# A change to a kernel

A Trainium2 kernel in raw Bass. Each change is traced through the code before it is run; then its result is given, and at the end why.

## The inputs

From the reference program:

~~~python
kernel_name = 'mk_xattn_ffn_d4_seqx_r4_b090d6'
~~~

The reference program's inputs, by name, type and shape:

~~~text
x: float32 [2, 1024, 256]
ctx_1024: float32 [2, 77, 256]
fside_Bx16xSxS2_0: float32 [2, 16, 1024, 77]
mask_Bx1xS2_ik0: int32 [2, 1, 77]
mask_Bx1xSxS2_bf0: bool [2, 1, 1024, 77]
L0_xattn_Wq: float32 [1024, 256]
L0_xattn_bq: float32 [1024]
L0_xattn_Wk: float32 [1024, 256]
L0_xattn_bk: float32 [1024]
L0_xattn_Wv: float32 [1024, 256]
L0_xattn_bv: float32 [1024]
L0_xattn_Wo: float32 [256, 1024]
L0_xattn_bo: float32 [256]
L0_ffn_W_in: float32 [256, 1024]
L0_ffn_b_in: float32 [1024]
L0_ffn_W_out: float32 [1024, 256]
L0_ffn_b_out: float32 [256]
L1_xattn_Wq: float32 [256, 256]
L1_xattn_Wk: float32 [256, 256]
L1_xattn_Wv: float32 [256, 256]
L1_xattn_Wo: float32 [256, 256]
L1_xattn_W1: float32 [1024, 256]
L1_xattn_b1: float32 [1024]
L1_xattn_W2: float32 [256, 1024]
L1_xattn_b2: float32 [256]
L1_xattn_g1: float32 [256]
L1_xattn_be1: float32 [256]
L1_xattn_g2: float32 [256]
L1_xattn_be2: float32 [256]
L1_ffn_ln1_g: float32 [256]
L1_ffn_ln1_b: float32 [256]
L1_ffn_w_qkv: float32 [256, 768]
L1_ffn_b_qkv: float32 [768]
L1_ffn_w_o: float32 [256, 256]
L1_ffn_b_o: float32 [256]
L1_ffn_ln2_g: float32 [256]
L1_ffn_ln2_b: float32 [256]
L1_ffn_gate_w: float32 [256, 8]
L1_ffn_gate_b: float32 [8]
L1_ffn_W1: float32 [8, 256, 1024]
L1_ffn_b1: float32 [8, 1024]
L1_ffn_W2: float32 [8, 1024, 256]
L1_ffn_b2: float32 [8, 256]
L2_ffn_Wg: float32 [256, 8]
L2_ffn_bg: float32 [8]
L2_ffn_W1: float32 [8, 256, 1024]
L2_ffn_b1: float32 [8, 1024]
L2_ffn_W2: float32 [8, 1024, 256]
L2_ffn_b2: float32 [8, 256]
L3_xattn_wq: float32 [256, 256]
L3_xattn_bq: float32 [256]
L3_xattn_wk: float32 [256, 256]
L3_xattn_bk: float32 [256]
L3_xattn_wv: float32 [256, 256]
L3_xattn_bv: float32 [256]
L3_xattn_wo: float32 [256, 256]
L3_xattn_bo: float32 [256]
L3_ffn_Wr: float32 [256, 8]
L3_ffn_br: float32 [8]
L3_ffn_W1: float32 [8, 256, 1024]
L3_ffn_W2: float32 [8, 1024, 256]
~~~

## The kernel

This version passes the check below. Parts that the changes do not touch are left out, as marked.

~~~python
from contextlib import ExitStack, nullcontext
import concourse.bass as bass
from concourse import mybir
ALU = mybir.AluOpType
ACT = mybir.ActivationFunctionType
F32 = mybir.dt.float32
BF16 = mybir.dt.bfloat16
F16 = mybir.dt.float16
I32 = mybir.dt.int32
U8 = mybir.dt.uint8
AX = mybir.AxisListType.X
P = 128
BATCH, SEQ, D = 2, 1024, 256
TOK = BATCH * SEQ
NT = TOK // P
KD = D // P
KEYS = 77
MAIN = 64
REST = KEYS - MAIN
HEADS, DK = 16, 16
FF = 1024
FB = FF // P
EXPERTS = 8
CH = 512
NCH = TOK // CH
ROW = D + EXPERTS
PLACES = (EXPERTS * NT + 2) * P
RING = 4
EPS = 1e-5
NEG = -1e9
SEM_RANGES = (range(130, 175), range(175, 220))
LONG_SEMS = 220
EXPERT_BASE = 98272
ROUND = 12582912.0
class Core:
    def __init__(self, nc, ctx, dram):
        self.nc, self.dram = nc, dram
        sb = lambda name, shape, dt=F32: ctx.enter_context(nc.sbuf_tensor(name, shape, dt))
        self.x = sb("x_resid", [P, NT, D])
        self.rows = sb("x_norm", [P, NT, ROW])
        self.xn = self.rows[:, :, 0:D]
        self.xnT = sb("x_normT", [P, KD, TOK])
        self.ctxT = sb("ctxT_sb", [P, KD, BATCH * KEYS])
        self.ident = sb("ident", [P, P])
        self.stats, self.moments, self.rstd = sb("stats", [P, NT, 6]), sb("moments", [P, NT, 2]), sb("rstd", [P, NT])
        self.half = sb("minus_half", [P, 1])
        self.ps = ctx.enter_context(nc.psum_tensor("banks", [P, 8, CH], F32))
        self.side, self.taken, self.long = 0, 0, LONG_SEMS
        self.arrivals = {}
        self.expert_in = [self.lasting_semaphore(f"expert_in{v}") for v in range(4)]
        self.stream_stored, self.stores = self.lasting_semaphore("stream_stored"), 0
        self.reloaded, self.reloads = [self.lasting_semaphore(f"reloaded{g}") for g in range(NCH)], 0
    def lasting_semaphore(self, name):
        self.long += 1
        return self.nc.alloc_semaphore(name=name, num=self.long - 1)
    def arrival_counter(self, name):
        if name not in self.arrivals:
            self.arrivals[name] = [self.lasting_semaphore(f"{name}_in"), 0]
        return self.arrivals[name]
    def keep_busy(self, pe, bank, times):
        for _ in range(times):
            pe.matmul(self.ps[:, bank, 0:2 * P], self.ident[:], self.ident[:].unsqueeze(1).broadcast_to([P, 2, P]), start=True, stop=True)
    def store_stream(self, sp, stream, g):
        own = slice(4 * g, 4 * g + 4)
        sp.dma_start(stream.rearrange("(t p) d -> p t d", p=P)[:, own], self.x[:, own]).then_inc(self.stream_stored, 16)
        self.stores += 16
    def semaphore(self, ctx, name):
        s = self.nc.alloc_semaphore(name=name, num=SEM_RANGES[self.side][self.taken])
# ... lines 69 to 78 stand in the diff
    nc, dram = core.nc, core.dram
    core.inputs_in = core.lasting_semaphore("inputs_in")
    nc.sync.dma_start(core.x[:], dram["x"].rearrange("b (t p) d -> p (b t) d", p=P)).then_inc(core.inputs_in, 16)
    nc.sync.dma_start(core.ident[:], dram["identity"]).then_inc(core.inputs_in, 16)
    nc.sync.dma_start(core.ctxT[:], dram["ctxT"].rearrange("(k p) n -> p k n", p=P)).then_inc(core.inputs_in, 16)
class Loads:
    def __init__(self, core, ctx, name, counter=None):
        self.core, self.ctx, self.name = core, ctx, name
        self.counter, self.total, self.target = core.arrival_counter(counter or name), 0, None
        self.arrived = self.counter[0]
        self.at = {}
    def place(self, n, shape, dt=F32):
        self.at[n] = self.ctx.enter_context(self.core.nc.sbuf_tensor(f"{self.name}_{n}", shape, dt))
        self.total += 16
    def place_at(self, n, ap):
        self.at[n] = ap
        self.total += 16
    def fetch(self, eng, n, source):
        if self.target is None:
            self.counter[1] += self.total
            self.target = self.counter[1]
        eng.dma_start(self.at[n][:], source).then_inc(self.arrived, 16)
    def wait(self, eng):
        eng.wait_ge(self.arrived, self.target)
    def __getitem__(self, n):
        return self.at[n]
def layer_norm(core, name, src, dst, dstT=None, affineT=None, gain=None, shift=None, first=False, fetch=None, arrivals=None):
    nc = core.nc
    with ExitStack() as ctx:
        sb = lambda n, shape, dt=F32: ctx.enter_context(nc.sbuf_tensor(f"{name}_{n}", shape, dt))
        sem = lambda n: core.semaphore(ctx, f"{name}_{n}")
        stats, moments = sb("stats", [P, NT, 6]), sb("moments", [P, NT, 2])
        std, rstd = sb("std", [P, NT]), sb("rstd", [P, NT])
        stats_done, moments_done, std_done, rstd_done = sem("stats"), sem("moments"), sem("std"), sem("rstd")
        tile_normed, transposed, evacuated, gains_in = sem("normed"), sem("transposed"), sem("evac"), sem("gains")
        affine_done = sem("affine")
        if affineT is not None:
            gT, sT = affineT["gain"], affineT["shift"]
        if gain is not None:
            g_bc, s_bc = sb("gain", [P, D]), sb("shift", [P, D])
        block = core.stage(ctx)
        @block.sync
        def _(sp):
            if fetch is not None:
                fetch(sp)
            if gain is not None:
                sp.dma_start(g_bc[:], bcast(gain, P)).then_inc(gains_in, 16)
                sp.dma_start(s_bc[:], bcast(shift, P)).then_inc(gains_in, 16)
                sp.wait_ge(gains_in, 32)
        def evacuate(eng, is_act, g, k):
            out, in_ = dstT[:, k, g * CH:(g + 1) * CH], core.ps[:, 2 * g + k, :]
            if affineT is not None:
                if is_act:
                    return eng.activation(out, in_, ACT.Identity, bias=sT[:, k:k + 1], scale=gT[:, k:k + 1])
                return eng.tensor_scalar(out, in_, gT[:, k:k + 1], sT[:, k:k + 1], ALU.mult, ALU.add)
            return eng.copy(out, in_) if is_act else eng.tensor_copy(out, in_)
        @block.vector
        def _(dve):
            if first:
                dve.wait_ge(core.inputs_in, 48)
            for t in range(NT):
                if arrivals is not None and t % 4 == 0:
                    dve.wait_ge(arrivals[t // 4], 16 * core.reloads)
                dve.bn_stats(stats[:, t, :], src[:, t, :]).then_inc(stats_done, 1)
            for t in range(NT):
                dve.wait_ge(stats_done, t + 1)
                dve.bn_aggr(moments[:, t, :], stats[:, t, :]).then_inc(moments_done, 1)
            dve.wait_ge(moments_done, NT)
# ... lines 147 to 187 left out
def transpose_tokens(core, name, src, dstT):
    nc = core.nc
    with ExitStack() as ctx:
        transposed = core.semaphore(ctx, f"{name}_transposed")
        evacuated = core.semaphore(ctx, f"{name}_evac")
        block = core.stage(ctx)
# ... lines 194 to 211 left out
class RoutingConstants:
    def __init__(self, core, ctx):
        self.core, self.dram, self.loads = core, core.dram, Loads(core, ctx, "route")
        sb = lambda n, shape, dt=F32: ctx.enter_context(core.nc.sbuf_tensor(f"route_{n}", shape, dt))
# ... lines 216 to 219 left out
        self.ones, self.before, self.lanes = sb("ones", [P, P], BF16), sb("before_b", [P, P], BF16), sb("lanes", [P, P], F16)
# ... lines 221 to 223 left out
    def place_passing(self, ctx):
        sb = lambda n, shape: ctx.enter_context(self.core.nc.sbuf_tensor(f"route_{n}", shape, F32))
        self.loads.place_at("before", sb("before", [P, P]))
# ... lines 227 to 242 left out
        pool.tensor_copy(self.before[:], self.loads["before"][:]).then_inc(made, 1)
# ... lines 244 to 253 left out
class RoutedParams:
    def __init__(self, core, ctx, name, counter, gate_w, gate_b, b1=None, b2=None, affine=None):
        self.core, self.name, self.loads = core, name, Loads(core, ctx, f"{name}p", counter)
# ... lines 257 to 265 left out
        if b2 is not None:
            place("b2", [P, EXPERTS * D // P])
            sb = lambda n, shape, dt: ctx.enter_context(core.nc.sbuf_tensor(f"{name}_{n}", shape, dt))
# ... lines 269 to 302 left out
class Experts:
    def __init__(self, core, name, layer, w1, w2):
        self.core, self.name, self.w1_from, self.w2_from, self.base = core, name, w1, w2, 64 * layer
# ... lines 306 to 309 left out
    def keep(self, ctx, until):
        more = until - self.kept
        ctx.enter_context(self.core.nc.sbuf_tensor(f"{self.name}_kept{until}", [P, more, 2, KD * FF], F32, side="right"))
# ... lines 313 to 341 left out
class QuantisedWeights:
    def __init__(self, core, ctx):
        self.dram = core.dram
        sb = lambda n, shape, dt=F32: ctx.enter_context(core.nc.sbuf_tensor(f"qw_{n}", shape, dt))
# ... lines 346 to 359 left out
def query_softmax_attention(core, w, quant, route):
# ... lines 361 to 363 left out
    with ExitStack() as ctx:
        sb = lambda n, shape, dt=F32: ctx.enter_context(nc.sbuf_tensor(f"a0_{n}", shape, dt))
        sem = lambda n: core.semaphore(ctx, f"a0_{n}")
# ... lines 367 to 380 left out
        block = core.stage(ctx)
# ... lines 382 to 513 left out
def quantised_ffn(core, quant, fetch):
    nc, dram, ps = core.nc, core.dram, core.ps
    x, xn, xnT = core.x, core.xn, core.xnT
    with ExitStack() as ctx:
        sb = lambda n, shape, dt=F32: ctx.enter_context(nc.sbuf_tensor(f"q_{n}", shape, dt))
        sem = lambda n: core.semaphore(ctx, f"q_{n}")
# ... lines 520 to 534 left out
        block = core.stage(ctx)
# ... lines 536 to 670 left out
    def __init__(self, core, ctx, name, counter, wqT, wkT, wvT, woT, mask=None, bq=None, bk=None, bv=None, bo=None):
# ... lines 672 to 678 left out
        place("head_of", [P, 8])
        place("rest_of", [8 * REST, 8])
        if self.biased:
            place("bq", [P, KD])
            place("bk", [P, KD])
            place("bv", [P, D])
            place("bo", [P, D])
        if mask is not None:
            place("mask", [P, NT, KEYS], U8)
    def fetch(self, sp):
        fetch = self.loads.fetch
        fetch(sp, "wk", self.wkT.rearrange("(k p) d -> p k d", p=P))
        fetch(sp, "wv", self.wvT.rearrange("(k p) d -> p k d", p=P))
        fetch(sp, "head_of", self.dram["head_of"])
        fetch(sp, "rest_of", self.dram["rest_of"])
        if self.biased:
            fetch(sp, "bk", self.bk)
            fetch(sp, "bv", bcast(self.bv, P))
            fetch(sp, "bq", self.bq)
        fetch(sp, "wq", self.wqT.rearrange("(k p) d -> p k d", p=P))
        if self.mask is not None:
            fetch(sp, "mask", self.mask.rearrange("(t p) k -> p t k", p=P))
        fetch(sp, "wo", self.woT.rearrange("(k p) d -> p k d", p=P))
        if self.biased:
            fetch(sp, "bo", bcast(self.bo, P))
    def wait(self, eng):
        self.loads.wait(eng)
    def __getitem__(self, n):
        return self.loads[n]
def headed_cross_attention(core, name, w, out, bias=None, arrivals=None, fetch=None, stream=None, experts=None, early=0):
    nc, dram, ps = core.nc, core.dram, core.ps
    x, xn, xnT = core.x, core.xn, core.xnT
    W = BATCH * KEYS
    HW = 4 * KEYS
    QUADS, QROWS = 4, 2 * DK
    with ExitStack() as ctx:
        sb = lambda n, shape, dt=F32: ctx.enter_context(nc.sbuf_tensor(f"{name}_{n}", shape, dt))
        sem = lambda n: core.semaphore(ctx, f"{name}_{n}")
        head_of, quarter_of = w["head_of"], sb("quarter_of", [P, 2])
        qT = sb("qT", [P, KD, TOK])
        kbd = sb("kbd", [P, BATCH, KD, 2, KEYS])
        ctx_main, ctx_rest = sb("ctx_main", [P, KD, BATCH, 2, MAIN]), sb("ctx_rest", [P, KD, BATCH, 8, REST])
        v_main, v_rest = sb("v_main", [P, BATCH, 8, 2, DK]), sb("v_rest", [8 * REST, BATCH, 2, 8, DK])
        rest_of = w["rest_of"]
        s = sb("s", [P, 2, HEADS, KEYS])
        mx = sb("mx", [P, 2, HEADS])
        e, halves = sb("e", [P, 2, HEADS * KEYS]), sb("halves", [P, 2, HEADS, MAIN // 2])
        main_of = lambda t: e[:, t % 2, 0:HEADS * MAIN].rearrange("p (h k) -> p h k", k=MAIN)
        rest_part = lambda t: e[:, t % 2, HEADS * MAIN:HEADS * KEYS].rearrange("p (h k) -> p h k", k=REST)
        halved, rT_sb, rsT = sem("halved"), sem("rT_sb"), sb("rsT", [P, 2, KD * P])
        pT = sb("pT", [P, 2, 10, P])
        sums, rs, oT = sb("sums", [P, 2, HEADS]), sb("rs", [P, 2, HEADS, DK]), sb("oT", [P, 2, KD, P])
        rs_one, rs_wide = sb("rs_one", [P, 2, HEADS]), sem("rs_wide")
        if bias is not None:
            bt = sb("bt", [P, 3, HEADS, KEYS])
        else:
            mt, bt = w["mask"], sb("bt", [P, NT, KEYS])
        projection_bias = w.biased
        if projection_bias:
            bqT, bkT, bv_bc = w["bq"], w["bk"], w["bv"]
        bias_in = [sem(f"bias{i}") for i in range(3)]
        q_mm, q_sb, kv_mm, kbd_done, v_sb, zeros_done, ctx_done = (
            sem("q_mm"), sem("q_sb"), sem("kv_mm"), sem("kbd"), sem("v_sb"), sem("zeros"), sem("ctx"))
        stats, moments, rstd, half = core.stats, core.moments, core.rstd, core.half
        warm = sb("warm", [P, 1])
        stats_done, moments_done, eps_done, rstd_done, normed, xT_mm, xT_act, xT_dve, biased, v_raw, v_summed, out_stats = (
            sem(n) for n in ("stats", "moments", "eps", "rstd", "normed", "xT_mm", "xT_act", "xT_dve", "biased", "v_raw", "v_summed", "out_stats"))
# ... lines 746 to 752 stand in the diff
                fetch(sp)
                for g in range(NCH):
                    sp.wait_ge(arrivals[g], 16 * core.reloads)
                for e in range(early):
                    experts.fetch(sp, e)
                for g in range(NCH):
                    sp.wait_ge(y_sb, 4 * g + 4)
                    core.store_stream(sp, stream, g)
            else:
                for t in range(NT):
                    if t == 3:
                        fetch(sp)
                    if t >= 3:
                        sp.wait_ge(s_sb, t - 2)
                    sp.dma_start(bt[:, t % 3, :, :], bias[t]).then_inc(bias_in[t % 3], 16)
        @block.gpsimd
        def _(pool):
            by_batch = core.ctxT[:].rearrange("p k (b n) -> p k b n", b=BATCH)
            for k in range(KD):
                pool.tensor_copy(ctx_main[:, k], by_batch[:, k, :, 0:MAIN].unsqueeze(2).broadcast_to([P, BATCH, 2, MAIN])).then_inc(ctx_done, 1)
                pool.tensor_copy(ctx_rest[:, k], by_batch[:, k, :, MAIN:KEYS].unsqueeze(2).broadcast_to([P, BATCH, 8, REST])).then_inc(ctx_done, 1)
            pool.memset(v_main[:], 0.0).then_inc(zeros_done, 1)
            pool.wait_ge(zeros_done, 1)
            if arrivals is not None:
                for g in range(NCH):
                    own = slice(4 * g, 4 * g + 4)
                    pool.wait_ge(moments_done, 4 * g + 4)
                    pool.tensor_scalar(rstd[:, own], moments[:, own, 1], EPS, None, ALU.add).then_inc(eps_done, 1)
                    pool.wait_ge(eps_done, g + 1)
                    pool.tensor_tensor(rstd[:, own], rstd[:, own], half[:].broadcast_to([P, 4]), ALU.pow).then_inc(rstd_done, 1)
                pool.wait_ge(rstd_done, NCH)
            w.wait(pool)
            for b in range(BATCH):
                pool.wait_ge(v_raw, 3 * b + 3)
                if b:
                    pool.wait_ge(v_sb, 3 if projection_bias else 1)
                if projection_bias:
                    for h in range(2):
                        rows = slice(h * MAIN, (h + 1) * MAIN)
                        own = v_main[rows, b, :, h, :]
                        pool.tensor_tensor(own, own, bv_bc[rows].rearrange("p (j h d) -> p j h d", h=2, d=DK)[:, :, h, :], ALU.add).then_inc(v_sb, 1)
                        pool.wait_ge(v_sb, 3 * b + h + 1)
                    own = v_rest[:, b].rearrange("p g h d -> p (g h d)")
                    pool.tensor_tensor(own, own, bv_bc[0:8 * REST], ALU.add).then_inc(v_summed, 1)
                    pool.wait_ge(v_summed, b + 1)
                own = v_rest[:, b]
                pool.tensor_tensor(own, own, rest_of[:].unsqueeze(1).unsqueeze(3).broadcast_to([8 * REST, 2, 8, DK]), ALU.mult).then_inc(v_sb, 1)
            if projection_bias:
                pool.wait_ge(normed, NT)
                pool.wait_ge(v_sb, 3 * BATCH)
                pool.tensor_tensor(out[:], out[:], w["bo"][:].unsqueeze(1).broadcast_to([P, NT, D]), ALU.add).then_inc(biased, 1)
            def below_maximum(t):
                pool.wait_ge(max_done, t + 1)
                own = s[:, t % 2, :, :]
                pool.tensor_tensor(own, own, mx[:, t % 2, :].unsqueeze(2).broadcast_to([P, HEADS, KEYS]), ALU.subtract).then_inc(s_ready, 1)
            def row_sums(t):
                pool.wait_ge(exp_done, t + 1)
                if t >= 2:
                    pool.wait_ge(sums_done, t - 1)
                h, main = halves[:, t % 2], main_of(t)
                pool.tensor_tensor(h, main[:, :, 0:MAIN // 2], main[:, :, MAIN // 2:MAIN], ALU.add).then_inc(halved, 1)
                pool.wait_ge(halved, 3 * t + 1)
                pool.tensor_tensor(h[:, :, 0:MAIN // 4], h[:, :, 0:MAIN // 4], h[:, :, MAIN // 4:MAIN // 2], ALU.add).then_inc(halved, 1)
                pool.wait_ge(halved, 3 * t + 2)
                pool.tensor_tensor(h[:, :, 0:REST], h[:, :, 0:REST], rest_part(t), ALU.add).then_inc(halved, 1)
            below_maximum(0)
            for t in range(NT):
                if t + 1 < NT:
                    below_maximum(t + 1)
                row_sums(t)
            if arrivals is not None:
                for g in range(NCH - 1):
                    own = slice(4 * g, 4 * g + 4)
                    pool.wait_ge(out_moments, 4 * g + 4)
                    pool.tensor_scalar(rstd[:, own], moments[:, own, 1], EPS, None, ALU.add).then_inc(out_eps, 1)
                    pool.wait_ge(out_eps, g + 1)
                    pool.tensor_tensor(rstd[:, own], rstd[:, own], half[:].broadcast_to([P, 4]), ALU.pow).then_inc(out_rstd, 1)
        @block.vector
        def _(dve):
            count = [0]
            def link(ins):
                count[0] += 1
                ins.then_inc(chain, 1)
                dve.wait_ge(chain, count[0])
            def block_keys():
                w.wait(dve)
                link(dve.tensor_reduce(quarter_of[:], head_of[:].rearrange("p (j h) -> p h j", h=2), AX, ALU.max))
                link(dve.tensor_scalar(quarter_of[:], quarter_of[:], DK ** -0.5, None, ALU.mult))
                dve.wait_ge(kv_mm, 1)
                for k in range(KD):
                    keys = ps[:, k, 0:W].rearrange("p (b n) -> p b n", b=BATCH)
                    for h in range(2):
                        if projection_bias:
                            dve.tensor_scalar(kbd[:, :, k, h, :], keys, bkT[:, k:k + 1], quarter_of[:, h:h + 1], ALU.add, ALU.mult).then_inc(kbd_done, 1)
                        else:
                            dve.tensor_scalar(kbd[:, :, k, h, :], keys, quarter_of[:, h:h + 1], None, ALU.mult).then_inc(kbd_done, 1)
            def limits():
                if bias is None:
                    link(dve.tensor_scalar(bt[:], mt[:], -3e38, 3e38, ALU.mult, ALU.add))
                    link(dve.scalar_tensor_tensor(bt[:], mt[:], NEG, bt[:], ALU.mult, ALU.add))
            def normed_tokens(g):
                if arrivals is not None:
                    dve.wait_ge(rstd_done, g + 1)
                for t in range(4 * g, 4 * g + 4):
                    dve.tensor_scalar(xn[:, t, :], x[:, t, :], moments[:, t, 0:1], rstd[:, t:t + 1], ALU.subtract, ALU.mult).then_inc(normed, 1)
            def tokens_turned(g):
                dve.wait_ge(xT_mm, 2 * g + 2)
                dve.tensor_copy(xnT[:, 1, g * CH:(g + 1) * CH], ps[:, 5, :]).then_inc(xT_dve, 1)
            def statistics(g):
                for t in range(4 * g, 4 * g + 4):
                    if t % 4 == 0:
                        dve.wait_ge(arrivals[g], 16 * core.reloads)
                    dve.bn_stats(stats[:, t, :], x[:, t, :]).then_inc(stats_done, 1)
                for t in range(4 * g, 4 * g + 4):
                    dve.wait_ge(stats_done, t + 1)
                    dve.bn_aggr(moments[:, t, :], stats[:, t, :]).then_inc(moments_done, 1)
            def scores(t):
                i = t % 2
                dve.wait_ge(s_mm, t + 1)
                if t >= 2:
                    dve.wait_ge(exp_done, t - 1)
                if bias is not None:
                    dve.wait_ge(bias_in[t % 3], 16 * (t // 3 + 1))
                    by_quad = lambda v: v.rearrange("p (k r h) n -> p r k (h n)", k=KD, r=QUADS)
                    ins = dve.tensor_tensor(by_quad(s[:, i, :, :]), ps[:, 0:QUADS, 0:HW].rearrange("p r (k c) -> p r k c", k=KD),
                                            by_quad(bt[:, t % 3, :, :]), ALU.add)
                else:
                    for k in range(KD):
                        half = s[:, i, 8 * k:8 * k + 8, :].rearrange("p (r h) n -> p r h n", r=QUADS)
                        raw = ps[:, 0:QUADS, k * 2 * KEYS:(k + 1) * 2 * KEYS].rearrange("p r (h n) -> p r h n", h=2)
                        ins = dve.tensor_tensor(half, raw, bt[:, t, :].unsqueeze(1).unsqueeze(1).broadcast_to([P, QUADS, 2, KEYS]), ALU.min)
                ins.then_inc(s_sb, 1)
            def maxima(t):
                dve.wait_ge(s_sb, t + 1)
                dve.tensor_reduce(mx[:, t % 2, :], s[:, t % 2, :, :], AX, ALU.max).then_inc(max_done, 1)
            def reciprocals(t):
                dve.wait_ge(halved, 3 * t + 3)
                dve.tensor_reduce(sums[:, t % 2, :], halves[:, t % 2, :, 0:MAIN // 4], AX, ALU.add).then_inc(sums_done, 1)
                dve.wait_ge(sums_done, t + 1)
                if t >= 2:
                    dve.wait_ge(rs_wide, t - 1)
                dve.reciprocal(rs_one[:, t % 2, :], sums[:, t % 2, :]).then_inc(rs_done, 1)
            def normalise(t):
                dve.wait_ge(o_mm, t + 1)
                dve.wait_ge(rT_sb, t + 1)
                if t >= 2:
                    dve.wait_ge(y_mm, t - 1)
                dve.tensor_tensor(oT[:, t % 2].rearrange("p k n -> p (k n)"), ps[:, 6, 0:KD * P], rsT[:, t % 2, :], ALU.mult).then_inc(oT_sb, 1)
# ... lines 901 to 950 left out
        def _(act):
# ... lines 952 to 980 left out
            def exponential(t):
                act.wait_ge(s_ready, t + 1)
                if t >= 2:
                    act.wait_ge(pT_mm, 3 * (t - 1))
                    act.wait_ge(halved, 3 * (t - 1))
# ... lines 986 to 1080 left out
            pe.wait_ge(kbd_done, 2 * KD)
            pe.wait_ge(v_raw, 3 * BATCH)
            scores(0)
            turn_tokens(3)
            queries(2)
            scores(1)
            queries(3)
            pe.wait_ge(q_sb, KD * NCH)
            pe.wait_ge(v_sb, (3 if projection_bias else 1) * BATCH)
            for t in range(NT):
                i = t % 2
                if t + 2 < NT:
                    scores(t + 2)
                if t:
                    turn_reciprocals(t - 1)
                pe.wait_ge(exp_done, t + 1)
                for q in range(3):
                    n = 3 * t + q
                    if n >= 2:
                        pe.wait_ge(pT_sb, n - 1)
                    for j in range(4 if q else 2):
                        if q:
                            rows, at = P, (4 * (q - 1) + j) * P
                        else:
                            rows, at = 8 * REST, HEADS * MAIN + j * 8 * REST
                        mm = pe.transpose(ps[0:rows, 4 + n % 2, j * P:(j + 1) * P], e[:, i, at:at + rows], core.ident[:])
                    mm.then_inc(pT_mm, 1)
                if t:
                    project(t - 1)
                if t:
                    pe.wait_ge(oT_sb, t)
                for g in range(KD):
                    pe.wait_ge(pT_sb, 3 * t + 2 + g)
                    for q in range(QUADS):
                        pe.matmul(ps[q * QROWS:(q + 1) * QROWS, 6, g * P:(g + 1) * P], v_main[:, t // 8, 4 * g + q].rearrange("p h d -> p (h d)"),
                                  pT[:, i, 4 * g + q, :], start=True, stop=False)
                    mm = pe.matmul(ps[:, 6, g * P:(g + 1) * P], v_rest[:, t // 8, g].rearrange("p h d -> p (h d)"), pT[0:8 * REST, i, 8 + g, :],
                                   start=False, stop=True)
                mm.then_inc(o_mm, 1)
            turn_reciprocals(NT - 1)
            project(NT - 1)
class PlainAttentionInputs:
    def __init__(self, core, ctx):
        self.dram, self.loads = core.dram, Loads(core, ctx, "a2", "a0v")
        self.loads.place("ctx", [KEYS, BATCH, D])
        self.loads.place("mask", [P, BATCH, KEYS], I32)
    def fetch(self, sp):
        self.loads.fetch(sp, "ctx", self.dram["ctx"].rearrange("b k d -> k b d"))
        self.loads.fetch(sp, "mask", bcast(self.dram["mask_ik"], P))
    def wait(self, eng):
        self.loads.wait(eng)
    def __getitem__(self, n):
        return self.loads[n]
def plain_cross_attention(core, inputs, params, stream, experts, early):
    nc, dram, ps = core.nc, core.dram, core.ps
    x, xn, xnT = core.x, core.xn, core.xnT
    with ExitStack() as ctx:
        sb = lambda n, shape, dt=F32: ctx.enter_context(nc.sbuf_tensor(f"a2_{n}", shape, dt))
        sem = lambda n: core.semaphore(ctx, f"a2_{n}")
        ctx_sb, mi = inputs["ctx"], inputs["mask"]
        mf, warm = sb("mf", [P, BATCH, KEYS]), sb("warm", [P, 1])
        s, p = sb("s", [P, NT, KEYS]), sb("p", [P, NT, KEYS])
        mx, below, sums, rs = sb("mx", [P, NT]), sb("below", [P, NT]), sb("sums", [P, NT]), sb("rs", [P, NT])
        pT = sb("pT", [KEYS, NT, P])
        shares = sb("shares", [P, 4, D])
        stats, moments, rstd, half = core.stats, core.moments, core.rstd, core.half
        b2_split, b2_moved, masked, stats_done, moments_done, eps_done, rstd_done, normed, xT_mm, xT_sb = (
# ... lines 1148 to 1154 stand in the diff
            inputs.fetch(sp)
            params.fetch(sp)
            params.store_parts(sp, b2_split, b2_moved)
            params.load_parts(sp, b2_split, b2_moved)
            for g in range(NCH):
                sp.wait_ge(core.reloaded[g], 16 * core.reloads)
            for e in range(early):
                experts.fetch(sp, e)
            for g in range(NCH):
                sp.wait_ge(joined, 3 * g + 3)
                sp.wait_ge(y_sb, g + 1)
                core.store_stream(sp, stream, g)
            sp.wait_ge(b2_moved, 32)
        @block.gpsimd
        def _(pool):
            for g in range(NCH):
                own = slice(4 * g, 4 * g + 4)
                pool.wait_ge(moments_done, 4 * g + 4)
                pool.tensor_scalar(rstd[:, own], moments[:, own, 1], EPS, None, ALU.add).then_inc(eps_done, 1)
                pool.wait_ge(eps_done, g + 1)
                pool.tensor_tensor(rstd[:, own], rstd[:, own], half[:].broadcast_to([P, 4]), ALU.pow).then_inc(rstd_done, 1)
            params.split_output_bias(pool, b2_split)
            for g in range(NCH):
                for j in range(3):
                    n = 3 * g + j
                    pool.wait_ge(share_sb, n + 1)
                    pool.tensor_tensor(x[:, 4 * g + j, :], x[:, 4 * g + j, :], shares[:, n % 4, :], ALU.add).then_inc(joined, 1)
        @block.tensor
        def _(pe):
            def turn_tokens(g):
                pe.wait_ge(normed, 4 * g + 4)
                if g:
                    pe.wait_ge(xT_sb, KD * g)
                for k in range(KD):
                    for j in range(4):
                        mm = pe.transpose(ps[:, T_BANKS[k], j * P:(j + 1) * P], xn[:, 4 * g + j, k * P:(k + 1) * P], core.ident[:])
                    mm.then_inc(xT_mm, 1)
            def scores(g):
                pe.wait_ge(xT_sb, KD * g + KD)
                if g:
                    pe.wait_ge(s_ready, g)
                for t in range(4 * g, 4 * g + 4):
                    for k in range(KD):
                        mm = pe.matmul(ps[:, S_BANK, t % 4 * KEYS:(t % 4 + 1) * KEYS], xnT[:, k, t * P:(t + 1) * P],
                                       core.ctxT[:, k, t // 8 * KEYS:(t // 8 + 1) * KEYS], start=(k == 0), stop=(k == KD - 1))
                mm.then_inc(s_mm, 1)
            def turn_shares(g):
                pe.wait_ge(exp_done, 4 * g + 4)
                if g:
                    pe.wait_ge(pT_sb, g)
                for j in range(4):
                    mm = pe.transpose(ps[0:KEYS, P_BANK, j * P:(j + 1) * P], p[:, 4 * g + j, :], core.ident[:])
                mm.then_inc(pT_mm, 1)
            def values(g):
                pe.wait_ge(pT_sb, g + 1)
                for j in range(4):
                    t = 4 * g + j
                    if g and j == 3:
                        pe.wait_ge(y_sb, g)
                    elif g:
                        pe.wait_ge(share_sb, 3 * g - 2 + j)
                    pe.matmul(ps[:, Y_BANKS[j], 0:D], pT[:, t, :], ctx_sb[:, t // 8, :], start=True, stop=True).then_inc(y_mm, 1)
            core.keep_busy(pe, T_BANKS[0], 12)
            turn_tokens(0)
            core.keep_busy(pe, Y_BANKS[0], 1)
            scores(0)
            turn_tokens(1)
            core.keep_busy(pe, Y_BANKS[0], 1)
# ... lines 1223 to 1374 left out
def feed_forward_between_norms(core, name, w, after, func):
    nc, ps = core.nc, core.ps
    x, xn, xnT = core.x, core.xn, core.xnT
    with ExitStack() as ctx:
        sb = lambda n, shape, dt=F32: ctx.enter_context(nc.sbuf_tensor(f"{name}_{n}", shape, dt))
        sem = lambda n: core.semaphore(ctx, f"{name}_{n}")
# ... lines 1381 to 1391 left out
        out_stats, out_moments, out_rstd, centred_done, x_done = sem("out_stats"), sem("out_moments"), sem("out_rstd"), sem("centred"), sem("x")
# ... lines 1393 to 1397 left out
        block = core.stage(ctx)
# ... lines 1399 to 1490 left out
        def _(pool):
# ... lines 1492 to 1505 left out
            for t in range(NT + 2):
                if t < NT:
                    inverse_deviation(t, moments, rstd, out_moments, out_eps, out_rstd)
# ... lines 1509 to 1513 left out
        def _(dve):
# ... lines 1515 to 1531 left out
            for t in range(NT + 5):
# ... lines 1533 to 1554 left out
                if has(b):
                    dve.wait_ge(out_rstd, b + 1)
# ... lines 1557 to 1580 left out
def routed_layer(core, name, kind, src, stream, func, params, route, experts, fetched, ready, last=False):
    nc, dram, ps = core.nc, core.dram, core.ps
    x, xn, xnT = core.x, core.xn, core.xnT
    table = dram["scratch_rows"][0:TOK + 1, :]
    local = kind == "threshold"
    G = {"top2": 2, "threshold": EXPERTS, "top1": 1}[kind]
    S = min(G * NT + EXPERTS, EXPERTS * NT)
    W = NT if local else S
    COLS = G * W if local else W
    with ExitStack() as ctx:
        sb = lambda n, shape, dt=F32: ctx.enter_context(nc.sbuf_tensor(f"{name}_{n}", shape, dt))
        sem = lambda n: core.semaphore(ctx, f"{name}_{n}")
        experts.keep(ctx, EXPERTS)
        slot_of = lambda e: e * -1 + (EXPERTS - 1)
        biased, affine = params.b1_from is not None, params.affine is not None
        b1_sb = params["b1"] if biased else None
        wg_sb, bg_sb, wide_gate = params["wg"], params["bg"], sb("wide_gate", [P, KD, 32])
        rank, counting, earlier = route.rank, route.counting, route.earlier
        if affine:
            g_sb, s_sb = params["gain"], params["shift"]
        moments, rstd, half = core.moments, core.rstd, core.half
        ones_b, before_b, lanes_b, tokens = route.ones, route.before, route.lanes, route.tokens
        tiles_b = route.marked_tiles[:] if local else route.tiles[:, 0:W]
        if not local:
            m1, m2, r1, e2 = (sb(n, [P, NT]) for n in ("m1", "m2", "r1", "e2"))
        chosen = sb("chosen", [P, NT + 1, EXPERTS], BF16)
        tiles_of, start, ends = sb("tiles_of", [P, EXPERTS]), sb("start", [P, EXPERTS]), sb("ends", [P, EXPERTS])
        tile_at, lane_at = sb("tile_at", [P, G, NT], F16), sb("lane_at", [P, G, NT], F16)
        ids = sb("ids", [P, COLS + 4], I32)
        ends_of, room_of = sb("ends_of", [P, 1]), sb("room_of", [P, 1])
        lf = sb("lf", [1, 1])
        expert, column, last_pair_sb = sb("expert", [1, S + 2], I32), sb("column", [1, S + 4], I32), sb("last_pair", [1, 1], I32)
        rows, rowsT = sb("rows", [P, RING, ROW]), sb("rowsT", [P, 2, KD, P])
        hT, y = sb("hT", [P, 2, FB, P]), sb("y", [P, RING, D])
        weight, row_ids, bias = sb("weight", [P, RING]), sb("row_ids", [P, 2 * RING], I32), sb("bias", [P, 2, FB])
        opened, warm = sb("opened", [P, 1]), sb("warm", [P, 1])
        early = rows[:].rearrange("p v d -> p (v d)")
        lg, picks, slot = (early[:, a * NT * EXPERTS:b * NT * EXPERTS] for a, b in ((0, 1), (1, 3), (3, 4)))
        lg, slot = (v.rearrange("p (t e) -> p t e", e=EXPERTS) for v in (lg, slot))
        picks = picks.rearrange("p (g t e) -> p g t e", g=2, e=EXPERTS)
        t1, t2 = picks[:, 0], picks[:, 1]
        place, quot, by_mask = (early[:, a:a + n] for a, n in ((512, G * NT), (640, G * NT), (768, EXPERTS * EXPERTS)))
        place, quot = (v.rearrange("p (g t) -> p g t", t=NT) for v in (place, quot))
        by_mask = by_mask.rearrange("p (a b) -> p a b", a=EXPERTS)
        by_expert = early[:, 912:912 + EXPERTS]
        turned = rowsT[:].rearrange("p u k n -> p (u k n)")
        reached = turned[0:EXPERTS - 1, 0:S + 2]
        w8 = core.rows[:, :, D:D + EXPERTS]
        halfs = lambda v: v.bitcast(F16)
        lane_hits = halfs(xnT[:, 0, :]).rearrange("p (u n t) -> p u n t", u=2, t=NT)
        lanes_wide = halfs(xnT[:, 1, 0:P * NT // 2]).rearrange("p (n t) -> p n t", t=NT)
        tiles_wide = halfs(xnT[:, 1, P * NT // 2:(P + W) * NT // 2]).rearrange("p (w t) -> p w t", t=NT)
        tile_hits = halfs(y[:].rearrange("p v d -> p (v d)"))[:, 0:G * NT * W].rearrange("p (g w t) -> p g w t", g=G, t=NT)
        tokens_at = halfs(hT[:].rearrange("p u f n -> p (u f n)"))[:, 0:G * NT * W].rearrange("p (g w t) -> p g w t", g=G, t=NT)
        w1_tile = xnT[:].rearrange("p u (k f) -> p u k f", k=KD)
        eps_done, rstd_done, tile_normed, gate_wide = sem("eps"), sem("rstd"), sem("normed"), sem("gate_wide")
        transposed, evac_act, evac_dve = sem("transposed"), sem("evac_act"), sem("evac_dve")
        stored, made, x_in = sem("stored"), sem("made"), core.reloaded
        logits_sb, logits_mm, wide, ends_known, pairs_done, where_mm, where_done = (
            sem(n) for n in ("logits_sb", "logits_mm", "wide", "ends_known", "pairs", "where_mm", "where"))
        core.reloads += not last
        experts_ready = sem("experts_ready")
        g_mm, chain, act_in, act_out, w_done, chosen_done, rank_mm = (
            sem("g_mm"), sem("chain"), sem("act_in"), sem("act_out"), sem("w"), sem("chosen"), sem("rank_mm"))
        parts_done, lanes_done, table_mm, ids_done = sem("parts"), sem("lanes"), sem("table_mm"), sem("ids")
        ids_in, ids_seen, tail_in, y_free, y_taken, acc_in = (
            sem("ids_in"), sem("ids_seen"), sem("tail"), sem("y_free"), sem("y_taken"), sem("acc_in"))
        row_free = sem("row_free")
        rT_mm, rT_sb, h_mm, hT_sb, y_mm, y_sb, w1_in = (
# ... lines 1650 to 1656 stand in the diff
        turns_before = lambda g, own: sum(((c, k) in DVE_TURNS) == own for c in range(g + 1) for k in range(KD))
        STORED = 16 * (NCH + 1)
        PAIRS = 4
        def each_pair(eng, last_pair, step, finish=None):
            with eng.Fori(0, S // 2 // PAIRS) as g:
                with eng.If(g * PAIRS <= last_pair):
                    for q in range(PAIRS):
                        step(g * PAIRS + q, q)
                    if finish is not None:
                        with eng.If(last_pair < g * PAIRS + PAIRS):
                            finish()
        def each_tile(eng, step):
            last_pair = eng.value_load(last_pair_sb[:], min_val=0, max_val=S // 2 - 1)
            def pair(i, q):
                with eng.If(i <= last_pair):
                    for u in range(2):
                        step(i * 2 + u, u, 2 * q + u, i, last_pair)
            each_pair(eng, last_pair, pair)
            return last_pair
        @block.sync
        def _(sp):
            def arrived(e):
                experts.landed(sp, e)
                sp.sem_inc(experts_ready, 1)
            for g in range(NCH):
                sp.wait_ge(tile_normed, 4 * g + 4)
                sp.dma_start(table[g * CH:(g + 1) * CH, 0:D].rearrange("(t p) d -> p t d", p=P), xn[:, 4 * g:4 * g + 4]).then_inc(stored, 16)
            for e in range(fetched):
                arrived(e)
            for v in range(2):
                sp.wait_ge(rows_in[v], 16)
            for e in range(fetched, fetched + 2):
                experts.fetch(sp, e)
            for e in range(fetched, EXPERTS):
                arrived(e)
                if e + 2 < EXPERTS:
                    experts.fetch(sp, e + 2)
            sp.wait_ge(acc_in, 1)
            if not last:
                for g in range(NCH):
                    own = slice(4 * g, 4 * g + 4)
                    sp.dma_start(x[:, own], stream.rearrange("(t p) d -> p t d", p=P)[:, own]).then_inc(x_in[g], 16)
        @block.gpsimd
        def _(pool):
            for g in range(ready, NCH):
                own = slice(4 * g, 4 * g + 4)
                pool.tensor_scalar(rstd[:, own], moments[:, own, 1], EPS, None, ALU.add).then_inc(eps_done, 1)
                pool.wait_ge(eps_done, g - ready + 1)
                pool.tensor_tensor(rstd[:, own], rstd[:, own], half[:].broadcast_to([P, 4]), ALU.pow).then_inc(rstd_done, 1)
            pool.memset(wide_gate[:], 0.0).then_inc(gate_wide, 1)
            pool.wait_ge(gate_wide, 1)
            params.wait(pool)
            pool.tensor_copy(wide_gate[:, :, 0:EXPERTS], wg_sb[:]).then_inc(gate_wide, 1)
            pool.memset(chosen[:, NT, :], 0.0).then_inc(made, 1)
            pool.tensor_copy(ids[:, COLS:COLS + 3], route.pad_id[:].broadcast_to([P, 3])).then_inc(made, 1)
            pool.dma_start(opened[:], dram["lane"]).then_inc(y_out, 16)
            pool.wait_ge(ends_known, 1)
            pool.tensor_scalar(lf[:], ends[0:1, EXPERTS - 1:EXPERTS], 0.5, -0.75, ALU.mult, ALU.add).then_inc(pairs_done, 1)
            pool.wait_ge(pairs_done, 1)
            pool.tensor_scalar(lf[:], lf[:], ROUND, ROUND, ALU.add, ALU.subtract).then_inc(pairs_done, 1)
            pool.wait_ge(pairs_done, 2)
            pool.tensor_scalar(lf[:], lf[:], 0.0, None, ALU.max).then_inc(pairs_done, 1)
            pool.wait_ge(pairs_done, 3)
            pool.tensor_copy(last_pair_sb[:], lf[:]).then_inc(pairs_done, 1)
            def gather(s, w):
                if local:
                    at = pool.value_load(column[0:1, bass.ds(s, 1)], min_val=0, max_val=COLS + 1)
# ... lines 1724 to 2077 left out
def self_attention(core, w, acc, params, stream, experts, early, kept):
# ... lines 2079 to 2081 left out
    with ExitStack() as ctx:
        sb = lambda n, shape, dt=F32: ctx.enter_context(nc.sbuf_tensor(f"sa_{n}", shape, dt))
        sem = lambda n: core.semaphore(ctx, f"sa_{n}")
# ... lines 2085 to 2106 left out
        with ExitStack() as c2:
            sb2 = lambda n, shape, dt=F32: c2.enter_context(nc.sbuf_tensor(f"sp_{n}", shape, dt))
# ... lines 2109 to 2122 left out
            block = core.stage(c2)
# ... lines 2124 to 2276 left out
        with ExitStack() as c3:
            sb3 = lambda n, shape, dt=F32: c3.enter_context(nc.sbuf_tensor(f"sh_{n}", shape, dt))
# ... lines 2279 to 2288 left out
            block = core.stage(c3)
# ... lines 2290 to 2508 left out
def token_projection(core, name, w, acc, stream):
    nc, ps = core.nc, core.ps
    with ExitStack() as ctx:
# ... lines 2512 to 2514 left out
        block = core.stage(ctx)
# ... lines 2516 to 2564 left out
        core = Core(nc, ctx, dram)
# ... lines 2566 to 2689 left out
~~~

## The check

Each version is built for the chip and then run in the instruction-level simulator with its race detector on. The run must end, and the outputs must be finite and agree with the reference within bounds. A version can fail by a data race, a semaphore race, a deadlock, NaN or inf, wrong values, a read of memory that it has not written, or a refusal by the build. The simulator fills memory that was never written with NaN and refuses most reads of bytes that still belong to an earlier tile.

## Change 1, to the kernel above

~~~diff
--- before.py
+++ after.py
@@ -69,10 +69,10 @@
         ctx.callback(self.nc.release_semaphore, s)
         self.taken += 1
         return s
-    def stage(self, ctx):
+    def stage(self, ctx, gpsimd_done=False):
         self.side, self.taken = 1 - self.side, 0
         self.nc.gpsimd.sem_clear(SEM_RANGES[self.side])
-        return ctx.enter_context(self.nc.Block())
+        return ctx.enter_context(self.nc.Block(no_gpsimd_drain=gpsimd_done))
 def bcast(ap, n):
     return ap.unsqueeze(0).broadcast_to([n] + list(ap.shape))
 def load_inputs(core):
@@ -746,7 +746,7 @@
         out_moments, out_eps, out_rstd = sem("out_moments"), sem("out_eps"), sem("out_rstd")
         s_mm, s_sb, chain, max_done, s_ready, exp_done, pT_mm, pT_sb, sums_done, rs_done, rT_mm, o_mm, oT_sb, y_mm, y_sb = (
             sem(x) for x in ("s_mm", "s_sb", "chain", "max", "s_ready", "exp", "pT_mm", "pT_sb", "sums", "rs", "rT_mm", "o_mm", "oT_sb", "y_mm", "y_sb"))
-        block = core.stage(ctx)
+        block = core.stage(ctx, gpsimd_done=True)
         @block.sync
         def _(sp):
             if bias is None:
@@ -1148,7 +1148,7 @@
             sem(n) for n in ("b2_split", "b2_moved", "masked", "stats", "moments", "eps", "rstd", "normed", "xT_mm", "xT_sb"))
         s_mm, s_ready, max_done, below_done, exp_done, rs_done, pT_mm, pT_sb, y_mm, y_sb, share_sb, joined, out_stats, out_moments = (
             sem(n) for n in ("s_mm", "s_ready", "max", "below", "exp", "rs", "pT_mm", "pT_sb", "y_mm", "y_sb", "share", "joined", "out_stats", "out_moments"))
-        block = core.stage(ctx)
+        block = core.stage(ctx, gpsimd_done=True)
         T_BANKS, S_BANK, P_BANK, Y_BANKS = (0, 1), 2, 3, (4, 5, 6, 7)
         @block.sync
         def _(sp):
@@ -1650,7 +1650,7 @@
             sem(n) for n in ("rT_mm", "rT_sb", "h_mm", "hT_sb", "y_mm", "y_sb", "w1_in"))
         y_out = core.lasting_semaphore(f"{name}_y_out")
         rows_in = [core.lasting_semaphore(f"{name}_rows_in{v}") for v in range(RING)]
-        block = core.stage(ctx)
+        block = core.stage(ctx, gpsimd_done=True)
         R_BANK, H_BANK, Y_BANK, RANK_BANK, TABLE_BANK = (0, 7), (1, 3), (5, 6), 5, 6
         GATE_BANK, TURNED_BANK, WHERE_BANK, SPARE_BANK, COLUMN_AT = 0, 2, 7, 4, CH // 2
         DVE_TURNS = ((2, 1), (3, 1))
~~~

### Trace

1. The hunks in order.
 - `stage` gains `gpsimd_done=False` and passes it as `nc.Block(no_gpsimd_drain=gpsimd_done)`. The side flip and `sem_clear(SEM_RANGES[self.side])` are unchanged.
 - `headed_cross_attention` sets it. The GpSimd buffers are ctx_main, ctx_rest, v_main, v_rest, `out`, s, halves and `core.rstd`.
 - `plain_cross_attention` sets it. The buffers are rstd, the b2 parts and x.
 - `routed_layer` sets it. GpSimd there also issues DMAs: `opened`, gathers under `rows_in`, and work under `y_out`.
 No shape, bank, index or explicit wait changes.

2. What is removed is GpSimd's drain at the end of three blocks. At risk are its last instructions and DMAs against the next stage, the reuse of freed SBUF, and the semaphore clear. The Trainium skill says consecutive Pool instructions are not a barrier between Q7 cores, and that completion reaches only what waits on the semaphore. So each tail is checked through its waits.

3. Headed, early writes. The two `ctx_done` copies per k (four increments) feed the value projections on the tensor engine, whose waits are left out. v_main and v_rest close visibly: `pe.wait_ge(v_sb, (3 if projection_bias else 1) * BATCH)` waits for 6 or 2 before any value matmul. Batch 0 ends at 3 or 1, batch 1 at 6 or 2.

4. Headed, per-tile writes with NT = 16. `row_sums(t)` makes three `halved` increments, 48 in all. `reciprocals(t)` waits `halved >= 3 * t + 3`: 3 at t=0, 24 at t=7, 48 at t=15. `below_maximum(15)` is the 16th `s_ready`, and `exponential(15)` waits for 16. With `arrivals` None, the last GpSimd instruction is therefore seen by VectorE inside the block.

5. Headed with `arrivals` ends differently: for g = 0, 1, 2, `pool.tensor_tensor(rstd[:, own], ..., ALU.pow).then_inc(out_rstd, 1)`. Does anyone wait for `out_rstd` = 3? No such wait is printed; the VectorE tail is left out. The next routed stage recomputes only `range(ready, NCH)`, so it probably uses rstd[:, 0:12] as left. The order then rests on an unseen wait or drain. Pow g=2 needs `out_moments` 12 and stands behind `row_sums(15)`; time alone is not order. This stays open.

6. Headed issues no DMA from GpSimd; its loads and stores are on `sp`. `biased` adds to `out` once; its readers are in left-out lines.

7. Plain. The rstd writes raise `rstd_done` to 4, and the normalisation that uses them leads to `normed`, on which the printed transposes wait. `split_output_bias` raises `b2_split`, passed to the sync engine's part stores, which end with `sp.wait_ge(b2_moved, 32)`. The last GpSimd work is the joins: n = 0..11, 12 increments. `sp.wait_ge(joined, 3 * g + 3)` takes 3, 6, 9, 12, so the final join is waited for before its store. This tail is closed by that line.

8. Routed, compute. rstd raises `rstd_done`, wide_gate raises `gate_wide`, and `last_pair_sb` raises `pairs_done`. The first two precede the routing and the third the expert loops, whose consumers cannot start without them; the exact waits are left out.

9. Routed, DMAs. Could a gather or an output write be in flight when the block ends and land in freed `rows`, or be missed by the reload of x? `y_out` and each `rows_in[v]` are `lasting_semaphore`s, numbered from 220, outside both cleared ranges 130..174 and 175..219. A late DMA increment on them cannot meet a clear. The reload of x stands after `sp.wait_ge(acc_in, 1)`, one increment raised when accumulation is over. The wait behind it, the `finish` step for the last pair and any look-ahead gather are in lines 1724 to 2077, unprinted.

10. Semaphore clear. A stage clears the range of the side not in use by the stage just before it, so a late GpSimd increment there meets a clear only one stage further on. That clear is issued on GpSimd itself and after another block has ended. The tail increments `halved`, `joined` and `out_rstd` are far from it.

11. Space, operands and deadlock: nothing is allocated, no operand is new, and no wait is added.

12. Weighing. Tails 4 and 7 close in print, and the DMA semaphores of 9 are outside the clears. The riskiest accesses are the next stage's read of rstd[:, 0:12] and the last routed DMAs; a fault there would be a data race. The line that most nearly closes the DMA side is `sp.wait_ge(acc_in, 1)`. No printed line shows an unordered pair, so a pass is forecast with real doubt.

Verdict before the run: it passes the check (chance of passing: 64 in 100).

### Result

The version failed with a semaphore race.

~~~text
SemaphoreRace: Pool (I-18898) clears semaphore 157:a3_out_rstd from 3 to 0 but is not ordered after these increments of it, which may then land after it:
  Pool (I-17312) (incremented it to 3)
~~~

## Trying a fix

Pool increment I-17312 raises `a3_out_rstd`, semaphore 157, to 3; Pool's clear I-18898 resets it from 3 without being ordered after that increment. The headed tail's `range(NCH - 1)` is three groups, so the third `ALU.pow` makes it. Pool waits for `out_eps` before each pow, never for `out_rstd`. 157 lies in 130..174, which `stage` clears again two stages later. Step 10 trusted that distance and the shared engine, but neither is a completion wait. The drain at the headed block's end supplied one until `gpsimd_done=True` removed it; the routed block lost its drain too. Pool must see count 3 before leaving. The tail is the narrowest place. In the plain block, `joined` is waited for to 12; other printed Pool tails likely have consumers in left-out lines.

~~~diff
--- before.py
+++ after.py
@@ -828,4 +828,5 @@
                     pool.wait_ge(out_eps, g + 1)
                     pool.tensor_tensor(rstd[:, own], rstd[:, own], half[:].broadcast_to([P, 4]), ALU.pow).then_inc(out_rstd, 1)
+                pool.wait_ge(out_rstd, NCH - 1)
         @block.vector
         def _(dve):
~~~

The wait needs 3, exactly the increments the loop makes, so it counts all of them and puts Pool's later clear after them. It also completes rstd[:, 0:12] before Pool leaves the block. No producer depends on an instruction behind the wait, so it adds no deadlock, and it takes no space. The remaining risk is a second undrained increment in the routed block's left-out tail, hidden by this message. Chance of passing: 80 in 100.

The patched version passed the check.

The run confirms that a Pool wait for 3 removes the reported race, and no second fault appeared; no chip ran the patched version. It cures the fault, and `gpsimd_done=True` stays in all three blocks. "two stages later" is false: the next `stage` call clears 157. "Pool must see count 3" is too strong: another engine's wait before block end could serve. "likely have consumers" remains a guess.

## Why change 1 failed

Program order on Pool does not complete an engine instruction's increment before a later clear; a wait that counts it, ordered before the clear, does. The rule comes from the message. The Trainium skill agrees in principle: the sequencer waits only for dispatch of earlier engine instructions, while a drain waits for the engine to go idle.

The clear comes sooner than the trace and the try put it. A stage takes its semaphores from `SEM_RANGES[self.side]` before `stage` flips `side`. Its own `stage` call therefore clears the other range, and the next one flips back and runs `sem_clear` on the range that this stage used. Only the headed block's end lies between the last pow and that clear, so the drain there was the protection, and the routed block's drain comes too late to matter.

Whether the late increment could really land after that clear on a chip was not run.

The trace in hindsight. Step 10 went wrong: "The tail increments `halved`, `joined` and `out_rstd` are far from it." Its first sentence was false too: the next `stage` call clears the range of the stage just before it, with no stage between. So "after another block has ended" was false as well: only the headed block itself has ended by then. Distance in the program was taken for order, although step 5 had just said that "time alone is not order". Step 10 also leaned on the clear being "issued on GpSimd itself", as if the queue gave completion; step 2 had stated the opposite.

Step 5 had found the very instruction and that no printed line waits for 3, but asked only about the data in rstd, not about the semaphore. Following `out_rstd` from its last `then_inc` to `sem_clear` in the printed `stage`, and seeing no later `pool.wait_ge(out_rstd, ...)` in a fully printed GpSimd body, would have pointed to it; only a wait in another engine's left-out lines could still have given the order.

Step 12 therefore missed a pair that the printed lines made suspect, and expected a data race where a semaphore race came. Step 7's close of `joined` by a wait on the sync engine stands, and so does step 4's of `halved` by VectorE's wait: the patched version adds a GpSimd wait on neither, and it passed. The DMA doubt of step 9 is not a fault shown by any run: the patched version keeps that code.

To carry over. When a block-end drain is dropped, take the last increment that a compute instruction of that engine makes on each semaphore and find a wait, or another drain, that orders its completion before the later clear of that number; the clear standing on the same queue, or much later, does not count.
